# A change to a kernel

A Trainium2 kernel in Tile. Each change is traced through the code before it is run; then its result is given, and at the end why.

## The inputs

From the reference program:

~~~python
kernel_name = 'mk_rec_standalone_d1_rec_4c84f0'
~~~

The reference program's inputs, by name, type and shape:

~~~text
r_history: int32 [16384, 100]
r_target: int32 [16384]
L0_rec_near_pois: int32 [50000, 32]
L0_rec_E_in: float32 [50001, 32]
L0_rec_E_out: float32 [50001, 32]
L0_rec_E_hist: float32 [50001, 64]
L0_rec_E_tgt: float32 [50001, 64]
L0_rec_W1: float32 [128, 128]
L0_rec_b1: float32 [128]
L0_rec_W2: float32 [1, 128]
~~~

## The kernel

This version passes the check below.

~~~python
import math
from contextlib import ExitStack
import concourse.bass as bass
import concourse.tile as tile
from concourse import mybir
from concourse.bass import ds
from concourse.masks import make_identity
from concourse._compat import with_exitstack
F32 = mybir.dt.float32
I32 = mybir.dt.int32
U8 = mybir.dt.uint8
E = mybir.EngineType
AF = mybir.ActivationFunctionType
ALU = mybir.AluOpType
AX = mybir.AxisListType
P = 128
ITEMS = 50001
K = 32
G = 32
DE = 64
D = 128
HID = 128
B = 16384
L = 100
EPS = 1e-8
NSUB = 17
NITER = -(-ITEMS // (P * NSUB))
ROWS = NITER * P * NSUB
UC = B // P
BSUB = 4
LQ = 20
NCH = L // LQ
Q = 4
GS = 32
COLS = 512
NG = L * P // COLS
PER = NG // NCH
W = 1 + D
M = 2
HB = 3
XB = 2
ZB = 4
LS = 4
@with_exitstack
def kernel_body(
    ctx: ExitStack,
    tc: tile.TileContext,
    history: bass.AP,
    target: bass.AP,
    near: bass.AP,
    egeo: bass.AP,
    ehist: bass.AP,
    etgt: bass.AP,
    w1: bass.AP,
    b1: bass.AP,
    w2: bass.AP,
    out: bass.AP,
):
    nc = tc.nc
    const = ctx.enter_context(tc.tile_pool(name="const", bufs=1))
    dram = ctx.enter_context(tc.tile_pool(name="dram", bufs=1, space=bass.MemoryType.DRAM))
    table = nc.dram_tensor("table_0", [ROWS, W], F32, kind="Internal").ap()
    ttab = dram.tile([ROWS, D], F32, name="ttab")
    theres = [
        nc.dram_tensor(f"there{i}", [Q, GS, Q, LQ * GS], F32, kind="Internal").ap() for i in range(XB)
    ]
    ident = const.tile([P, P], F32, name="ident")
    make_identity(nc, ident)
    ones = const.tile([P, P], F32, name="ones")
    nc.vector.memset(ones, 1.0)
    b1_sb = const.tile([HID, 1], F32, name="b1_sb")
    w2_sb = const.tile([HID, 1], F32, name="w2_sb")
    w1_sb = const.tile([HID, D], F32, name="w1_sb")
    w1T = const.tile([D, HID], F32, name="w1T")
    pick = const.tile([HID, NG, GS], F32, name="pick")
    scale = 1.0 / math.sqrt(G)
    near_v = near.rearrange("(i p j) k -> i p j k", p=P, j=NSUB)
    egeo_v = egeo.rearrange("(i p j) d -> i p j d", p=P, j=NSUB)
    ehist_v = ehist.rearrange("(i p j) d -> i p j d", p=P, j=NSUB)
    table_v = table.rearrange("(i p j) d -> i p j d", p=P, j=NSUB)
    ttab_v = ttab.rearrange("(i p j) d -> i p j d", p=P, j=NSUB)
    num = const.tile([P, UC], F32, name="num")
    den = const.tile([P, UC], F32, name="den")
    tsum = const.tile([P, UC], F32, name="tsum")
    tsq = const.tile([P, UC], F32, name="tsq")
    tidx = const.tile([P, UC], I32, name="tidx")
    tidf = const.tile([P, UC], F32, name="tidf")
    root = const.tile([P, UC], F32, name="root")
    part = const.tile([P, UC], F32, name="part")
    n2 = const.tile([P, UC], F32, name="n2")
    pred = const.tile([P, UC], F32, name="pred")
    res = const.tile([P, UC], F32, name="res")
    psum1 = const.tile([P, 1], F32, name="psum1")
    total = const.tile([P, 1], F32, name="total")
    n1 = const.tile([P, 1], F32, name="n1")
    hist_v = history.rearrange("(p i j) l -> i p j l", p=P, j=BSUB)
    u_in = ctx.enter_context(tc.tile_pool(name="u_in", bufs=4))
    u_t = ctx.enter_context(tc.tile_pool(name="u_t", bufs=3))
    u_h = ctx.enter_context(tc.tile_pool(name="u_h", bufs=1))
    rows = [u_h.tile([P, LQ, W], F32, name=f"h{i}") for i in range(HB)]
    hists = {}
    def history_of(i):
        hists[i] = u_in.tile([P, BSUB, L], I32, name="hidx")
        nc.sync.dma_start(hists[i], hist_v[i])
    with (
        tc.manual_schedule(engines={E.Activation, E.DVE, E.SP}),
        tc.tile_pool(name="n_in", bufs=2) as n_in,
        tc.tile_pool(name="n_v", bufs=4) as n_v,
        tc.tile_pool(name="n_p", bufs=1) as n_p,
        tc.tile_pool(name="n_s", bufs=3) as n_s,
        tc.tile_pool(name="n_ps", bufs=2, space=bass.MemoryType.PSUM) as n_ps,
    ):
        its = {}
        subs = {}
        def load(it):
            nidx = n_in.tile([P, NSUB, K], I32, name="nidx")
            nc.sync.dma_start(nidx, near_v[it])
            own = n_in.tile([P, NSUB, 2 * G], F32, name="own")
            nc.sync.dma_start(own, egeo_v[it])
            row = n_in.tile([P, NSUB, W + G], F32, name="row")
            nc.sync.dma_start(row[:, :, 1 : 1 + DE], ehist_v[it])
            its[it] = (nidx, own, row)
        def gather(b):
            v = n_v.tile([P, M, K, 2, G], F32, name="v")
            subs[b]["v"] = v
            for m, s in enumerate(subs[b]["tiles"]):
                it, j = divmod(s, NSUB)
                if j == NSUB // 2 and it + 1 < NITER:
                    load(it + 1)
                nidx = its[it][0]
                for k in range(K):
                    nc.gpsimd.indirect_dma_start(
                        out=v[:, m, k].rearrange("p t d -> p (t d)"),
                        out_offset=None,
                        in_=egeo,
                        in_offset=bass.IndirectOffsetOnAxis(ap=nidx[:, j, k : k + 1], axis=0),
                    )
        def products(b):
            n = len(subs[b]["tiles"])
            v = subs[b]["v"][:, 0:n]
            own_ps = n_ps.tile([P, M, 1, 2 * G], F32, name="own_ps")
            for m, s in enumerate(subs[b]["tiles"]):
                it, j = divmod(s, NSUB)
                nc.scalar.copy(own_ps[:, m, 0, :], its[it][1][:, j, :])
            prod = n_p.tile([P, M, K, 2, G], F32, name="prod")
            nc.vector.tensor_tensor(
                prod[:, 0:n].rearrange("p m k t d -> p m k (t d)"),
                v.rearrange("p m k t d -> p m k (t d)"),
                own_ps[:, 0:n].to_broadcast([P, n, K, 2 * G]),
                ALU.mult,
            )
            sc = n_s.tile([P, M, 2, K], F32, name="sc")
            nc.vector.tensor_reduce(
                sc[:, 0:n].rearrange("p m t k -> p m k t"), prod[:, 0:n], AX.X, ALU.add
            )
            top = n_s.tile([P, M, 2], F32, name="top")
            nc.vector.tensor_reduce(top[:, 0:n], sc[:, 0:n], AX.X, ALU.max)
            nc.vector.tensor_scalar(top[:, 0:n], top[:, 0:n], -scale, None, ALU.mult)
            ex = n_ps.tile([P, M, 2, K], F32, name="ex")
            tot = n_s.tile([P, M, 2, 1], F32, name="tot")
            for m in range(n):
                for t in range(2):
                    nc.scalar.activation(
                        ex[:, m, t, :],
                        sc[:, m, t, :],
                        AF.Exp,
                        bias=top[:, m, t : t + 1],
                        scale=scale,
                        accum_out=tot[:, m, t, :],
                    )
            subs[b]["ex"] = (ex, tot)
        def attended(b):
            n = len(subs[b]["tiles"])
            ex, tot = subs[b]["ex"]
            wv = n_p.tile([P, M, 2, G, K], F32, name="wv")
            for m in range(n):
                for t in range(2):
                    nc.vector.tensor_tensor(
                        wv[:, m, t].rearrange("p d k -> p k d"),
                        subs[b]["v"][:, m, :, t, :],
                        ex[:, m, t, :].rearrange("p (k o) -> p k o", o=1).to_broadcast([P, K, G]),
                        ALU.mult,
                    )
            nc.vector.reciprocal(tot[:, 0:n], tot[:, 0:n])
            att = n_s.tile([P, M, 2, G], F32, name="att")
            nc.vector.tensor_reduce(att[:, 0:n], wv[:, 0:n], AX.X, ALU.add)
            for m, s in enumerate(subs[b]["tiles"]):
                it, j = divmod(s, NSUB)
                nc.vector.tensor_tensor(
                    its[it][2][:, j, 1 + DE : W].rearrange("p (t d) -> p t d", t=2),
                    att[:, m],
                    tot[:, m].to_broadcast([P, 2, G]),
                    ALU.mult,
                )
        def finish(b):
            for s in subs.pop(b)["tiles"]:
                it, j = divmod(s, NSUB)
                row = its[it][2]
                if j == NSUB - 1 or (it == NITER - 1 and j == NSUB - 2):
                    j0 = NSUB - 1 if it == NITER - 1 and j == NSUB - 1 else 0
                    js = slice(j0, j + 1)
                    nc.scalar.copy(row[:, js, W : W + G], row[:, js, 1 + DE : 1 + DE + G])
                    nc.vector.tensor_reduce(row[:, js, 0], row[:, js, 1:W], AX.X, ALU.add)
                    nc.sync.dma_start(
                        ttab_v[it][:, js, DE:D], row[:, js, 1 + DE + G : W + G]
                    )
                    nc.scalar.dma_start(table_v[it][:, js, :], row[:, js, 0:W])
                if j == NSUB - 1:
                    del its[it]
        NT = NITER * NSUB
        batches = [range(s, min(s + M, NT)) for s in range(0, NT, M)]
        load(0)
        nc.sync.dma_start(b1_sb, b1.rearrange("(h o) -> h o", o=1))
        nc.sync.dma_start(w2_sb, w2.rearrange("o h -> h o"))
        nc.sync.dma_start(w1_sb, w1)
        nc.sync.dma_start(tidx, target.rearrange("(p c) -> p c", p=P))
        history_of(0)
        history_of(1)
        for b in range(len(batches) + 2):
            if b < len(batches):
                subs[b] = {"tiles": batches[b]}
                gather(b)
            if b == 1:
                nc.scalar.dma_start(ttab[0 : ITEMS - 1, 0:DE], etgt[0 : ITEMS - 1, :])
                nc.scalar.dma_start(ttab[ITEMS - 1 : ITEMS, 0:DE], etgt[ITEMS - 1 : ITEMS, :])
                nc.vector.tensor_copy(tidf, tidx)
                nc.vector.memset(pick, 0.0)
                for g in range(NG):
                    nc.vector.tensor_copy(pick[:, g, g : g + 1], w2_sb)
                w1_ps = n_ps.tile([D, HID], F32, name="w1_ps")
                nc.tensor.transpose(w1_ps, w1_sb, ident)
                nc.vector.tensor_copy(w1T, w1_ps)
            if 0 <= b - 2 < len(batches):
                attended(b - 2)
                finish(b - 2)
            if 0 <= b - 1 < len(batches):
                products(b - 1)
    with (
        tc.manual_schedule(engines={E.PE, E.Activation, E.DVE, E.SP, E.Pool}),
        tc.tile_pool(name="u_x", bufs=2) as u_x,
        tc.tile_pool(name="u_b", bufs=1) as u_b,
        tc.tile_pool(name="u_m", bufs=3) as u_m,
        tc.tile_pool(name="u_z", bufs=1) as u_z,
        tc.tile_pool(name="u_s", bufs=3) as u_s,
        tc.tile_pool(name="ps_r", bufs=3, space=bass.MemoryType.PSUM) as ps_r,
        tc.tile_pool(name="ps_s", bufs=2, space=bass.MemoryType.PSUM) as ps_s,
    ):
        users = {}
        landed, went, turned, moved, hid, zs = {}, {}, {}, {}, {}, {}
        bank, first, second, third = {}, {}, {}, {}
        zr = [u_z.tile([HID, 2, COLS], F32, name=f"z{i}") for i in range(ZB)]
        xbs = [u_b.tile([P, Q, LQ, GS], F32, name=f"xb{i}") for i in range(XB)]
        SYNC = mybir.DependencyInfo(
            mybir.DependencyClass.Sync, mybir.DependencyReason.DATA
        )
        def after(one, other):
            tc.add_manual_dep(one.ins, other.ins.name, SYNC, reason="waited for once for all that follows")
        def covered(one, other):
            tc.declare_no_dep(one.ins, other.ins, reason="a later wait or one engine's order covers it")
        def target_rows(c):
            t = u_t.tile([P, D], F32, name="t")
            nc.gpsimd.indirect_dma_start(
                out=t,
                out_offset=None,
                in_=ttab[0:ITEMS, :],
                in_offset=bass.IndirectOffsetOnAxis(ap=tidx[:, c : c + 1], axis=0),
            )
            users[c] = {"t": t, "hidx": hists[c // BSUB][:, c % BSUB, :]}
        def target_work(c):
            u = users[c]
            t = u["t"]
            nc.vector.tensor_reduce(tsum[:, c : c + 1], t, AX.X, ALU.add)
            junk = u_t.tile([P, D], F32, name="junk", bufs=1)
            nc.scalar.activation(junk, t, AF.Square, accum_out=tsq[:, c : c + 1])
            keep = u_s.tile([P, L], F32, name="keep")
            idf = u_s.tile([P, L], F32, name="idf", bufs=1)
            nc.vector.tensor_copy(idf, u["hidx"])
            nc.vector.tensor_scalar(keep, idf, 0.0, None, ALU.not_equal)
            nc.vector.scalar_tensor_tensor(
                keep, idf, tidf[:, c : c + 1], keep, ALU.not_equal, ALU.mult
            )
            u["keep"] = keep
            u["hsum"] = u_s.tile([P, L], F32, name="hsum")
        def gather(s):
            c, k = divmod(s, NCH)
            for q in range(LQ):
                l = k * LQ + q
                landed[s, q] = nc.gpsimd.indirect_dma_start(
                    out=rows[s % HB][:, q, :],
                    out_offset=None,
                    in_=table,
                    in_offset=bass.IndirectOffsetOnAxis(
                        ap=users[c]["hidx"][:, l : l + 1], axis=0
                    ),
                )
        def blocks(s):
            c, k = divmod(s, NCH)
            u = users[c]
            h = rows[s % HB]
            x = u_x.tile([P, LQ, D], F32, name="x")
            made = nc.vector.tensor_tensor(
                x,
                h[:, :, 1:W],
                u["t"].rearrange("p (o d) -> p o d", o=1).to_broadcast([P, LQ, D]),
                ALU.mult,
            )
            copy = nc.vector.tensor_copy(
                u["hsum"][:, k * LQ : (k + 1) * LQ], h[:, :, 0:1].rearrange("p q o -> p (q o)")
            )
            for q in range(LQ - 1):
                gone = landed.pop((s, q))
                covered(made, gone)
                covered(copy, gone)
            xb = xbs[s % XB]
            turn = nc.vector.transpose(
                xb.rearrange("p b q j -> p q b j"), x.rearrange("p q (b i) -> p q b i", b=Q)
            )
            if s >= XB:
                after(copy, first.pop(s - XB))
                for r in range(s - XB, -1, -XB):
                    for other in went[r]:
                        covered(turn, other)
            turned[s] = xb
        def move(s):
            xb = turned.pop(s)
            there = theres[s % XB]
            for a in range(Q):
                one = nc.sync.dma_start(
                    there[:, :, a, :].rearrange("b i n -> i b n"),
                    xb[a * GS : (a + 1) * GS].rearrange("p b q j -> p b (q j)"),
                )
                went.setdefault(s, []).append(one)
            xT = u_m.tile([D, Q * LQ * GS], F32, name="xT")
            nc.sync.dma_start(xT, there.rearrange("b i a n -> (b i) (a n)"))
            moved[s] = xT
        def hidden(n):
            s, m = divmod(n, PER)
            if n % 2 == 0:
                hid[n // 2] = ps_r.tile([HID, 2, COLS], F32, name="z_ps")
            one = nc.tensor.matmul(
                hid[n // 2][:, n % 2, :],
                w1T,
                moved[s][:, m * COLS : (m + 1) * COLS],
                start=True,
                stop=True,
            )
            if m == 0:
                first[s] = one
            if m == PER - 1:
                moved.pop(s)
        def relu(pair):
            zs[pair] = zr[pair % ZB]
            second[pair] = nc.scalar.activation(zs[pair], hid.pop(pair), AF.Relu, bias=b1_sb)
            if pair >= ZB:
                covered(second[pair], second.pop(pair - ZB))
                covered(second[pair], third.pop(2 * (pair - ZB)))
                covered(second[pair], third.pop(2 * (pair - ZB) + 1))
        def scored(n):
            c, g = divmod(n, NG)
            if g == 0:
                bank[c] = ps_s.tile([GS, COLS], F32, name="bank")
            third[n] = nc.tensor.matmul(
                bank[c], pick[:, g, :], zs[n // 2][:, n % 2, :], start=g == 0, stop=g == NG - 1
            )
            if n % 2 == 1:
                zs.pop(n // 2)
        def weights(c):
            flat = u_t.tile([GS, COLS], F32, name="flat", bufs=2)
            nc.vector.transpose(
                flat.rearrange("p (g n) -> p n g", g=GS), bank.pop(c).rearrange("p (n j) -> p n j", j=GS)
            )
            score = u_s.tile([P, L], F32, name="score")
            of = flat[:, 0 : Q * L].rearrange("p (k a q) -> p k a q", k=NCH, a=Q)
            for a in range(Q):
                nc.sync.dma_start(
                    score[a * GS : (a + 1) * GS, :].rearrange("p (k q) -> p k q", k=NCH), of[:, :, a, :]
                )
            users[c]["score"] = score
        def ended(c):
            u = users.pop(c)
            ea = u_s.tile([P, L], F32, name="ea", bufs=2)
            nc.scalar.activation(ea, u["score"], AF.Exp)
            u["ea"] = ea
            return u
        def summed(c, u):
            ea = u["ea"]
            nc.vector.tensor_tensor(ea, ea, u["keep"], ALU.mult)
            nc.vector.tensor_reduce(den[:, c : c + 1], ea, AX.X, ALU.add)
            nc.vector.tensor_tensor(ea, ea, u["hsum"], ALU.mult)
            nc.vector.tensor_reduce(num[:, c : c + 1], ea, AX.X, ALU.add)
        USERS = UC
        last = USERS * NCH
        groups = USERS * NG
        target_rows(0)
        target_work(0)
        for s in range(last + 3):
            c, k = divmod(s, NCH)
            if s < last:
                if k == 0 and c % BSUB == 2 and 0 < c // BSUB and c // BSUB + 1 < UC // BSUB:
                    history_of(c // BSUB + 1)
                if k == 1 and c + 1 < USERS:
                    target_rows(c + 1)
                gather(s)
                blocks(s)
                move(s)
                if k == 3 and c + 1 < USERS:
                    target_work(c + 1)
            for m in range(PER):
                n = s * PER + m
                if n < groups:
                    hidden(n)
                    if n % 2 == 1:
                        relu(n // 2)
                if 0 <= n - LS < groups:
                    scored(n - LS)
            done, left = divmod(s - NCH, NCH)
            if 0 <= done < USERS and left == 1:
                weights(done)
            if 0 <= done < USERS and left == 2:
                summed(done, ended(done))
    with (
        tc.manual_schedule(engines={E.PE, E.Activation, E.DVE, E.SP, E.Pool}),
        tc.tile_pool(name="f_p", bufs=1, space=bass.MemoryType.PSUM) as f_p,
    ):
        nc.scalar.activation(root, den, AF.Sqrt)
        nc.vector.tensor_scalar(n2, tsq, EPS * EPS, None, ALU.max)
        nc.scalar.activation(n2, n2, AF.Sqrt)
        nc.vector.reciprocal(root, root)
        nc.vector.tensor_tensor(part, num, root, ALU.mult)
        nc.vector.tensor_reduce(psum1, part, AX.X, ALU.add)
        s_ps = f_p.tile([P, 1], F32, name="s_ps")
        nc.tensor.matmul(s_ps, ones, psum1, start=True, stop=True)
        nc.vector.tensor_copy(total, s_ps)
        nc.vector.tensor_tensor(n1, total, total, ALU.mult)
        nc.vector.tensor_scalar(n1, n1, float(D), EPS * EPS, ALU.mult, ALU.max)
        nc.scalar.activation(n1, n1, AF.Sqrt)
        nc.vector.tensor_scalar(pred, tsum, total, None, ALU.mult)
        nc.vector.tensor_scalar(n2, n2, n1, None, ALU.mult)
        nc.vector.reciprocal(n2, n2)
        nc.vector.tensor_tensor(pred, pred, n2, ALU.mult)
        nc.scalar.activation(res, pred, AF.Sigmoid)
        nc.sync.dma_start(out.rearrange("(p c) -> p c", p=P), res)
def kernel(
    r_history,
    r_target,
    L0_rec_near_pois,
    L0_rec_E_in,
    L0_rec_E_out,
    L0_rec_E_hist,
    L0_rec_E_tgt,
    L0_rec_W1,
    L0_rec_b1,
    L0_rec_W2,
):
    import numpy as _np
    import concourse.bacc as _bacc
    import concourse.tile as _tile
    from concourse import mybir as _mybir
    from concourse.bass_utils import run_bass_kernel_spmd as _run
    near = _np.asarray(L0_rec_near_pois)
    pad = _np.full((ROWS - near.shape[0], K), ITEMS - 1, dtype=near.dtype)
    egeo = _np.zeros((ROWS, 2 * G), dtype=_np.asarray(L0_rec_E_in).dtype)
    egeo[:ITEMS, :G] = L0_rec_E_in
    egeo[:ITEMS, G:] = L0_rec_E_out
    ehist = _np.zeros((ROWS, DE), dtype=_np.asarray(L0_rec_E_hist).dtype)
    ehist[:ITEMS] = L0_rec_E_hist
    given = {
        "history": r_history,
        "target": r_target,
        "near": _np.concatenate([near, pad], axis=0),
        "egeo": egeo,
        "ehist": ehist,
        "etgt": L0_rec_E_tgt,
        "w1": L0_rec_W1,
        "b1": L0_rec_b1,
        "w2": L0_rec_W2,
    }
    nc = _bacc.Bacc("TRN2", target_bir_lowering=False, num_devices=1)
    arrays, args = {}, []
    for name, a in given.items():
        a = _np.ascontiguousarray(a)
        arrays[f"in_{name}_dram"] = a
        args.append(
            nc.dram_tensor(
                f"in_{name}_dram", a.shape, _mybir.dt.from_np(a.dtype), kind="ExternalInput"
            ).ap()
        )
    args.append(nc.dram_tensor("out_0_dram", (B,), F32, kind="ExternalOutput").ap())
    with _tile.TileContext(nc) as tc:
        kernel_body(tc, *args)
    r = _run(nc, [arrays], core_ids=[0])
    return r.results[0]["out_0_dram"]
~~~

## The check

Each version is built for the chip and then run in the instruction-level simulator with its race detector on. The run must end, and the outputs must be finite and agree with the reference within bounds. A version can fail by a data race, a semaphore race, a deadlock, NaN or inf, wrong values, a read of memory that it has not written, or a refusal by the build. The simulator fills memory that was never written with NaN and refuses most reads of bytes that still belong to an earlier tile. Tile gives a tile its slot at its first write; tiles of one tag take their slots in the order in which the code first writes them, while other ready work may be reordered; a deadlock over slots is found when the kernel is built.

## Change 1, to the kernel above

~~~diff
--- before.py
+++ after.py
@@ -59,11 +59,8 @@
     nc = tc.nc
     const = ctx.enter_context(tc.tile_pool(name="const", bufs=1))
     dram = ctx.enter_context(tc.tile_pool(name="dram", bufs=1, space=bass.MemoryType.DRAM))
-    table = nc.dram_tensor("table_0", [ROWS, W], F32, kind="Internal").ap()
+    table = dram.tile([ROWS, W], F32, name="table")
     ttab = dram.tile([ROWS, D], F32, name="ttab")
-    theres = [
-        nc.dram_tensor(f"there{i}", [Q, GS, Q, LQ * GS], F32, kind="Internal").ap() for i in range(XB)
-    ]
     ident = const.tile([P, P], F32, name="ident")
     make_identity(nc, ident)
     ones = const.tile([P, P], F32, name="ones")
@@ -323,16 +320,16 @@
             turned[s] = xb
         def move(s):
             xb = turned.pop(s)
-            there = theres[s % XB]
-            for a in range(Q):
-                one = nc.sync.dma_start(
-                    there[:, :, a, :].rearrange("b i n -> i b n"),
-                    xb[a * GS : (a + 1) * GS].rearrange("p b q j -> p b (q j)"),
+            xT = u_m.tile([D, Q, LQ * GS], F32, name="xT")
+            went[s] = [
+                nc.sync.dma_start(
+                    xT[b * GS : (b + 1) * GS, a, :],
+                    xb[a * GS : (a + 1) * GS, b].rearrange("p q j -> p (q j)"),
                 )
-                went.setdefault(s, []).append(one)
-            xT = u_m.tile([D, Q * LQ * GS], F32, name="xT")
-            nc.sync.dma_start(xT, there.rearrange("b i a n -> (b i) (a n)"))
-            moved[s] = xT
+                for b in range(Q)
+                for a in range(Q)
+            ]
+            moved[s] = xT.rearrange("d a n -> d (a n)")
         def hidden(n):
             s, m = divmod(n, PER)
             if n % 2 == 0:
@@ -344,9 +341,8 @@
                 start=True,
                 stop=True,
             )
-            if m == 0:
+            if m == PER - 1:
                 first[s] = one
-            if m == PER - 1:
                 moved.pop(s)
         def relu(pair):
             zs[pair] = zr[pair % ZB]
~~~

### Trace

1. Hunks in order.
   - (a) `table` becomes `dram.tile([ROWS, W], F32, name="table")`, and the two raw `there{i}` DRAM tensors go.
   - (b) `move` drops the bounce through DRAM. Sixteen SBUF-to-SBUF copies on `nc.sync` fill `xT`, now `[D, Q, LQ * GS]` in pool `u_m` (bufs=3). `went[s]` holds 16 entries instead of 4, and `moved[s]` is a flattened view.
   - (c) `first[s]` is recorded at `m == PER - 1` instead of `m == 0`.

2. Constants: LQ=20, NCH=5, Q=4, GS=32, COLS=512. NG = 100*128/512 = 25 and PER = 5. `xT` has 4*640 = 2560 free elements = 5*512. ROWS = 23*2176 = 50048.

3. Hunk (a), who writes `table` before it is read? `finish` does `nc.scalar.dma_start(table_v[it][:, js, :], row[:, js, 0:W])`.
   - For `it` 0 to 21 the store fires at j=16 with js 0..16.
   - For `it`=22 it fires at j=15 with js 0..15, then at j=16 with `j0 = 16` and js 16..16.
   - All 17 sub-rows of all 23 blocks are written, so all 50048 rows and all 129 columns are covered.
   - Column 0 comes from the reduction and columns 1..64 from the `ehist` load. Columns 65..128 come from `attended`, ahead of the store. No gathered row is unwritten.

4. Are gathers on `table` still ordered after those stores? `in_=table` now names a pool tile, so the stores and gathers are in the tile access history. `ttab` has the same arrangement: a pool tile written by strided views and read by an indirect DMA. Tile objects also go unsliced into this call already (`out=t`). The pool has bufs=1, and the two names, `table` and `ttab`, give two tags. Both live until the outer context ends. The operand is whole, so its offset is zero within its own tile. How the pool places two DRAM tiles is not printed; nothing shown suggests a conflict.

5. Hunk (b), is the layout the same?
   - Old: `there[b, i, a, n] = xb[a*32+i, b, n]`, then `xT[b*32+i, a*640+n] = there[b, i, a, n]`.
   - New: `xT[b*32 : b*32+32, a, :]` takes `xb[a*32 : a*32+32, b]`, so `xT[b*32+i, a, n] = xb[a*32+i, b, n]`.
   - First copy b=0,a=0: partitions 0..31 to 0..31. Middle b=2,a=1: source partitions 32..63, block 2, to partitions 64..95, columns 640..1279. Last b=3,a=3: partitions 96..127 to 96..127, columns 1920..2559.
   - Together the sixteen rectangles fill 128 x 2560 exactly once. Values agree.

6. Are the access patterns legal? Each side takes 32 partitions in dim 0 and one contiguous run of 640 fp32 in the free dimension. `xb[..., b]` is `[32, 20, 32]`, and its q and j are adjacent, so `"p q j -> p (q j)"` merges. No later dimension steps across partitions, which the Trainium skill's DMA page warns about. There is no cast, transpose or accumulate, so the SP queue may carry it. `score` is already moved SBUF to SBUF on this queue. Descriptor counts are tiny. `"d a n -> d (a n)"` merges a contiguous tile.

7. Do the copies read `xb` after `turn`? `turn` writes all of the tracked tile `xbs[s % XB]`, and each copy reads part of it. Those read-after-write dependencies remain, since `covered` is called only with `turn` as the later party.

8. Does the next `turn` overwrite `xb` too early? For s=2 the code declares no dependency of `turn(2)` on each of the 16 copies in `went[0]`. That leaves `after(copy, first.pop(0))`, where `copy` precedes `turn` on the Vector queue. So the matmul in `first[0]` must imply that all sixteen copies have landed. Previously any matmul did, because the single load of `xT` followed every store to `there`. Now each matmul waits only for copies that overlap its columns:
   - m=0: 0..511, a=0.
   - m=1: 512..1023, a=0 and 1.
   - m=2: 1024..1535, a=1 and 2.
   - m=3: 1536..2047, a=2 and 3.
   - m=4: 2048..2559, a=3.

   A record at m=0 would leave a=1..3 open. Hunk (c) records m=4. All 128 partitions are read, so every b is included. The Trainium skill's TensorE page states that matmuls start and complete in program order, so m=4 complete implies m=0..3 began, with every wait met. Therefore all 16 copies of s-2 are done before `copy(s)`, hence before `turn(s)`. The line `if m == PER - 1: first[s] = one` closes this.

9. Does sequencer order suffice between `copy` and `turn`? `copy` holds the wait, and Vector is strict FIFO, so `turn` cannot pass it. Middle trip s=300: `after` pops first[298], the matmul n=1494, traced in trip 298. The no-dependency loop runs r=298, 296, ..., 0. Older copies are covered by the same chain. Last trip s=639 pops first[637]. No key is missing: `hidden` runs through m=4 in each trip because groups = 3200 = 640*5.

10. Is the slot of `xT` reused safely? `u_m` has 3 slots, so `xT(3)` takes that of `xT(0)`. Its first copy waits for the five matmuls of s=0, and the remaining fifteen are issued after it on SP, whose wait is met before issue. The readers go through the `moved` view of the same tile. The sixteen writes are disjoint, so their unordered completion is harmless.

11. Can the later matmul in `first` create a cycle? `copy(s)` waits for n = 5(s-2)+4. That matmul needs its `xT(s-2)` copies, a `z_ps` slot freed by a relu traced earlier, and `w1T`. The relu's `z` buffer was freed by `scored` matmuls traced earlier. All of these precede `copy(s)` in the code order that every engine of this block keeps. `move(s)` waits on matmuls of s-3, also earlier. Every edge goes backwards.

12. Do other declared gaps depend on removed work? `covered(made, gone)` concerns the gathers, whose queue and count are unchanged. The relu coverage uses `second` and `third`, which are untouched. Nothing else named `there`. Rows in `rows[s % HB]` are still protected by their own history.

13. Semaphore sharing: up to 16 copies per trip run over 8 hardware-DMA processors, so two copies per trip may share one counter. The Trainium skill's DMA page warns that a wait can be met by a later DMA's partial increments. The waits are generated by Tile, and no hand-written count changes. Its handling of reuse is not printed, so this stays a residual risk. SP count is about 10,900 DMAs, fewer than the roughly 25,400 gathers on the Pool queue.

14. Space: `xT` is still 10,240 bytes per partition times 3, and PSUM is unchanged at 6+2 banks.

15. Weighing: no certain fault was found. The riskiest access is the overwrite of `xbs[s % XB]` by `turn` with sixteen dependencies dropped. It is closed by recording `first[s]` at the last of five in-order matmuls, which together wait for every quarter of `xT`. Less certain are the generated waits for many parallel copies. The forecast is a pass; if it fails, a race is likeliest.

Verdict before the run: it passes the check (chance of passing: 84 in 100).

### Result

The version passed the check. It also gave the right result on a Trainium2 chip.

## Why change 1 passed

A near version failed with a data race:

~~~text
RaceCondition: Single-core race (core 0)
WRITE(xb0_43246) without proper synchronization with prior op READ(xb0_43246) that updates DMAHW2_49 to 288, but this WRITE only waited on DMAHW2_49 >= 272. The prior op is SDMA packets on HWDGE queue of SP (qSPDynamicHW) engines 0,1,2,3,4,5,6,7,8,9,10,11,12,13,14,15 (#112 on engine 0).
Prior Instruction I-43339 :  SP DMACopy wait:S[DMAHW2_49]>=272 out=[dt.float32@xT_43325_set+246400:[[2560, 32], [1, 640]]] in=[dt.float32@xb0_43246_set+83840:[[2560, 32], [1, 640]]] queue=qSPDynamicHW mode=Copy oob_is_err=True cce_op=AluOpType.bypass single_packet=False ant_dge_precooked=False  update:S[DMAHW2_49]+=16
[cut]
~~~

From that version to this one:

~~~diff
--- before.py
+++ after.py
@@ -342,7 +342,6 @@
                 stop=True,
             )
-            if m == 0:
+            if m == PER - 1:
                 first[s] = one
-            if m == PER - 1:
                 moved.pop(s)
         def relu(pair):
~~~

Each trip now fills `xT` with sixteen independent copies that read `xb`. `turn` overwrites that buffer two trips later, and `covered(turn, other)` removes its own waits on them. The only stand-in is `after(copy, first.pop(s - XB))`, placed on a Vector instruction ahead of `turn`.

In the code, the five matmuls of a trip read columns 0..2559 on all 128 partitions. Together they wait for all sixteen copies. The Trainium skill's TensorE page states that matmuls start and complete in program order, so the one at `m == PER - 1` stands for all five.

The near version recorded the matmul at `m == 0`, which reads columns 0..511 and so waits only for the a=0 copies. Its message names a DMA from `xb0` at +83840 = 32*2560 + 1920 to `xT` at +246400 = 96*2560 + 640. That is a=1, b=3, columns 640..1279, which that matmul never reads. The write to `xb0` had waited for 272 where this copy brings the semaphore to 288. The message names the buffer but, as cut, not the writer; in the code `turn` is the only instruction that writes it.

Before the change, `m == 0` was enough: one load of the whole `xT` followed every store to `there`, so any matmul implied that `xb` had been read.

The rule comes from the code and the TensorE page; the message confirms the gap.

The trace in hindsight. The forecast was right. Step 8 decided it: its column table is correct on recount, and "A record at m=0 would leave a=1..3 open" fits the near version's a=1 copy.

Step 7 is false in "`covered` is called only with `turn` as the later party": `made`, `copy` and `second[pair]` are later parties too. Its conclusion stands, because none of those calls names the copies in `move` as either party.

Steps 4, 11 and 13 rested partly on unprinted builder behaviour: placement of DRAM tiles, the order each engine keeps, and reuse of DMA semaphores. The simulator pass settles these doubts for this build under the checker. On the chip only a right result is reported, which does not prove the absence of a race.

To carry over. When one load is split into parts and a recorded consumer stands in for dropped waits, check that this consumer, with those its engine completes before it, waits for every part.
